# Node windows: sixteen fixed partitions, a shorter row load and the matching fit test

A Trainium2 kernel in raw Bass, reviewed for correctness before it was run.

## The reference

~~~python
import numpy as np
import jax
import jax.numpy as jnp
def _softmax(x, axis=-1):
    return jax.nn.softmax(x, axis=axis)
def _gelu(x):
    return jax.nn.gelu(x, approximate=True)
def _silu(x):
    return jax.nn.silu(x)
def _sigmoid(x):
    return jax.nn.sigmoid(x)
def _layernorm(x, axis=-1, eps=1e-05):
    m = jnp.mean(x, axis=axis, keepdims=True)
    v = jnp.var(x, axis=axis, keepdims=True)
    return (x - m) / jnp.sqrt(v + eps)
def _scatter_add(tgt, idx, src, axis=0):
    return tgt.at[idx].add(src)
def _segment_sum(src, seg, n):
    return jax.ops.segment_sum(src, seg, n)
kernel_name = 'mk_gnn_resnorm_d1_gnn_r32_035ac2'
def setup_inputs(seed: int=0):
    np.random.seed(seed)
    _w = jnp.asarray
    def _rec_inputs():
        import jax
        import jax.numpy as jnp
        _gk = jax.random.key(seed)
        x = -0.000202 + 1 * jax.random.normal(jax.random.fold_in(_gk, 1), (50000, 128), jnp.float32)
        src = jax.random.randint(jax.random.fold_in(_gk, 2), (25000,), 0, 50000, jnp.int32)
        dst = jax.random.randint(jax.random.fold_in(_gk, 3), (25000,), 0, 50000, jnp.int32)
        _o = jnp.argsort(dst, stable=True)
        src = src[_o]
        dst = dst[_o]
        edge_weight = jax.random.uniform(jax.random.fold_in(_gk, 12), (25000,), jnp.float32, 0.0, 0.999998)
        return (x, src, dst, edge_weight)
    x, src, dst, edge_weight = _rec_inputs()
    def _L0_gnn_setup():
        import jax, jax.numpy as jnp
        import numpy as np
        N, E, H = (50000, 25000, 128)
        LN_EPS = 1e-05
        def layer_norm(x, gamma, beta):
            mu = jnp.mean(x, axis=-1, keepdims=True)
            var = jnp.mean((x - mu) ** 2, axis=-1, keepdims=True)
            return (x - mu) * jax.lax.rsqrt(var + LN_EPS) * gamma + beta
        key = jax.random.key(seed)
        ks = jax.random.split(key, 8)
        sc = 1.0 / np.sqrt(2 * H)
        return {'x': jax.random.normal(ks[0], (N, H), dtype=jnp.float32), 'edge_index': jax.random.randint(ks[1], (2, E), 0, N, dtype=jnp.int64), 'edge_weights': jax.random.uniform(ks[2], (E,), dtype=jnp.float32), 'msg_w': jax.random.normal(ks[3], (2 * H, H), dtype=jnp.float32) * sc, 'msg_b': jnp.zeros((H,), jnp.float32), 'msg_g': jnp.ones((H,), jnp.float32), 'msg_beta': jnp.zeros((H,), jnp.float32), 'upd_w': jax.random.normal(ks[4], (2 * H, H), dtype=jnp.float32) * sc, 'upd_b': jnp.zeros((H,), jnp.float32), 'upd_g': jnp.ones((H,), jnp.float32), 'upd_beta': jnp.zeros((H,), jnp.float32), 'gate_w': jax.random.normal(ks[5], (H, 1), dtype=jnp.float32) / np.sqrt(H), 'gate_b': jnp.zeros((1,), jnp.float32)}
    _L0_gnn_all = _L0_gnn_setup()
    _L0_gnn_in = {k: v for k, v in _L0_gnn_all.items() if k in ('msg_w', 'msg_b', 'msg_g', 'msg_beta', 'upd_w', 'upd_b', 'upd_g', 'upd_beta', 'gate_w', 'gate_b')}
    del _L0_gnn_all
    return {'x': x, 'src': src, 'dst': dst, 'edge_weight': edge_weight, 'L0_gnn_msg_w': _L0_gnn_in['msg_w'], 'L0_gnn_msg_b': _L0_gnn_in['msg_b'], 'L0_gnn_msg_g': _L0_gnn_in['msg_g'], 'L0_gnn_msg_beta': _L0_gnn_in['msg_beta'], 'L0_gnn_upd_w': _L0_gnn_in['upd_w'], 'L0_gnn_upd_b': _L0_gnn_in['upd_b'], 'L0_gnn_upd_g': _L0_gnn_in['upd_g'], 'L0_gnn_upd_beta': _L0_gnn_in['upd_beta'], 'L0_gnn_gate_w': _L0_gnn_in['gate_w'], 'L0_gnn_gate_b': _L0_gnn_in['gate_b']}
def reference(x, src, dst, edge_weight, L0_gnn_msg_w, L0_gnn_msg_b, L0_gnn_msg_g, L0_gnn_msg_beta, L0_gnn_upd_w, L0_gnn_upd_b, L0_gnn_upd_g, L0_gnn_upd_beta, L0_gnn_gate_w, L0_gnn_gate_b):
    import jax
    import jax.numpy as jnp
    def _L0_gnn_ref(x, edge_index, edge_weights, msg_w, msg_b, msg_g, msg_beta, upd_w, upd_b, upd_g, upd_beta, gate_w, gate_b):
        import jax, jax.numpy as jnp
        import numpy as np
        N, E, H = (50000, 25000, 128)
        LN_EPS = 1e-05
        def layer_norm(x, gamma, beta):
            mu = jnp.mean(x, axis=-1, keepdims=True)
            var = jnp.mean((x - mu) ** 2, axis=-1, keepdims=True)
            return (x - mu) * jax.lax.rsqrt(var + LN_EPS) * gamma + beta
        num_nodes = x.shape[0]
        src, dst = (edge_index[0], edge_index[1])
        em = jnp.concatenate([x[src], x[dst]], axis=-1)
        em = jax.nn.relu(layer_norm(em @ msg_w + msg_b, msg_g, msg_beta))
        em = em * edge_weights[:, None]
        msgs = jax.ops.segment_sum(em, dst, num_segments=num_nodes)
        counts = jax.ops.segment_sum(jnp.ones((src.shape[0], 1), x.dtype), dst, num_segments=num_nodes)
        valid = (counts > 0).astype(x.dtype)
        messages = msgs / (counts + 1e-08) * valid
        gate = jax.nn.sigmoid(x @ gate_w + gate_b)
        combined = jnp.concatenate([x, messages], axis=-1)
        h_new = jax.nn.relu(layer_norm(combined @ upd_w + upd_b, upd_g, upd_beta))
        return gate * h_new + (1.0 - gate) * x
    edge_index = jnp.stack([src, dst])
    x = _layernorm(x + _L0_gnn_ref(x, edge_index, edge_weight, L0_gnn_msg_w, L0_gnn_msg_b, L0_gnn_msg_g, L0_gnn_msg_beta, L0_gnn_upd_w, L0_gnn_upd_b, L0_gnn_upd_g, L0_gnn_upd_beta, L0_gnn_gate_w, L0_gnn_gate_b), axis=-1)
    return x
_drawn_inputs = setup_inputs
def setup_inputs(seed=0):
    import zlib
    import numpy as np
    out = dict(_drawn_inputs(seed))
    spreads = {'L0_gnn_msg_b': (0.0, 0.8),
     'L0_gnn_msg_g': (1.0, 0.6),
     'L0_gnn_msg_beta': (0.0, 0.8),
     'L0_gnn_upd_b': (0.0, 0.1),
     'L0_gnn_upd_g': (1.0, 0.2),
     'L0_gnn_upd_beta': (0.0, 0.298)}
    factors = {}
    for name, (base, spread) in spreads.items():
        noise = np.random.default_rng([zlib.crc32(name.encode()), seed]).standard_normal(out[name].shape)
        drawn = base * np.exp(spread * noise) if base else spread * noise
        out[name] = jnp.asarray(drawn.astype(out[name].dtype))
    for name, factor in factors.items():
        out[name] = (out[name] * factor).astype(out[name].dtype)
    return out
~~~

## The kernel before

This version passed the check below.

Parts that the change does not touch are left out, as marked.

~~~python
from contextlib import ExitStack
import concourse.bass as bass
import numpy as np
from concourse import mybir
ALU = mybir.AluOpType
ACT = mybir.ActivationFunctionType
AX = mybir.AxisListType
F32 = mybir.dt.float32
I32 = mybir.dt.int32
BF16 = mybir.dt.bfloat16
P = 128
T = 4
LN_EPS = 1e-05
COUNT_EPS = 1e-08
REACH = 9
HALF = P // 2
SPAN = (T - 1) * HALF + P
FAR = float(1 << 20)
ALWAYS = float(1 << 60)
LN_EXP_SET = 6
HEAD = 2
SLOTS = 4
ROW = P + 1
def tiles(ap):
    return ap.rearrange("p (t h) -> p t h", h=P)
class Step:
    def __init__(self, c, m=None, unroll=1):
        self.c, self.m, self.unroll = c, m, unroll
    def back(self, n):
        return Step(self.c - n, self.m, self.unroll)
    def over(self, n):
        return Step(self.c // n, self.m, self.unroll // n if self.m is not None else 1)
    def at(self, a=1, b=0):
        return a * self.c + b if self.m is None else self.m * (a * self.unroll) + (a * self.c + b)
    def inside(self, low, high):
        return self.m is not None or low <= self.c < high
def const_columns(wt):
    sizes = [P, P, T * P, 2 * T * P, 2 * T, 2, wt // T, 3, 1, T]
    return [sum(sizes[:i]) for i in range(len(sizes) + 1)]
def gnn_kernel(nc, x, src, dst, edge_weight, msg_w, msg_b, msg_g, msg_beta,
               upd_w, upd_b, upd_g, upd_beta, gate_w, gate_b, consts, out):
    N, H = x.shape
    E, = src.shape
    ET = -(-E // P)
    EG = -(-ET // T)
    assert H == P and ET == EG * T and P < ET <= 2 * P
    BN = T * P
    NB = -(-N // BN)
    NK = NB // 2
    assert NB == 2 * NK and NK == EG and EG % 2 == 1
    WT = NB * T
    LAST = N - BN
    assert 2 * E == N
    EDGE0 = -(-(T - 1) * HALF // P) * P
    PAD0 = EDGE0 + EG * BN
    MSG0 = PAD0 + -(-SPAN // P) * P
    C_IDENT, C_IOTA, C_PLACE, C_BOUND, C_BOUNDC, C_TBASE, C_BASE, C_PART, C_LIMIT, C_WIN, C_END = const_columns(WT)
    with ExitStack() as ctx:
        def sb(name, shape, dt=F32):
            return ctx.enter_context(nc.sbuf_tensor(name, shape, dt))
        def psum(name):
            return ctx.enter_context(nc.psum_tensor(name, [P, 512], F32))
        def sem(name):
            return ctx.enter_context(nc.semaphore(name))
        rows_dram = nc.dram_tensor("rows_scratch", [MSG0 + NB * BN, ROW], F32, kind="Internal").ap()
        const_in = sb("const_in", [P, C_END])
        ident = const_in[:, C_IDENT:C_IDENT + P]
        iota_row = const_in[:, C_IOTA:C_IOTA + P]
        iota_block = const_in[:, C_PLACE:C_PLACE + BN]
        block_base = const_in[:, C_BASE:C_BASE + NB]
        ones = sb("ones", [P, P])
        ones_bf = sb("ones_bf", [P, P], BF16)
        weights = sb("weights", [P, 4, P])
        w_src, w_dst, u_msg = weights[:, 0], weights[:, 1], weights[:, 3]
        u_x_gate = sb("u_x_gate", [P, ROW])
        msg_bias = sb("msg_bias", [P, T, P], BF16)
        columns = sb("columns", [P, 4])
        gate_bias = sb("gate_bias", [P, 1])
        gather_idx = sb("gather_idx", [P, EG, 2 * T], I32)
        dst_col = sb("dst_col", [P, ET])
        weight_col = sb("weight_col", [P, ET])
        start_row = sb("start_row", [1, P], I32)
        idx_slot = [sb(f"idx_slot{s}", [P, 2 * T], I32) for s in range(2)]
        pair_rows = [sb(f"pair_rows{s}", [P, 2 * T * P]) for s in range(SLOTS)]
        xsT = [sb(f"xsT{s}", [P, 512]) for s in range(2)]
        xdT = [sb(f"xdT{s}", [P, 512]) for s in range(2)]
# ... lines 87 to 93 left out
        x_rows = [sb(f"x_rows{s}", [P, 512]) for s in range(4)]
        window = [sb(f"window{s}", [P, T * ROW]) for s in range(4)]
        xT = [sb(f"xT{s}", [P, 512]) for s in range(2)]
        onehot = [sb(f"onehot{s}", [P, 512]) for s in range(2)]
# ... lines 98 to 120 left out
        ps_u = ctx.enter_context(nc.psum_tensor("ps_u", [P, 1024], F32))
# ... lines 122 to 157 left out
        starts = sb("starts", [P, 2 * T])
        ends = sb("ends", [P, T])
        block_start = sb("block_start", [P, 1])
        general = sb("general", [P, 1])
        general_i = sb("general_i", [P, 1], I32)
# ... lines 163 to 185 left out
        x_loaded = [walk_sem(f"x_loaded{s}") for s in range(4)]
        win_loaded = [walk_sem(f"win_loaded{s}") for s in range(4)]
        out_stored = [walk_sem(f"out_stored{s}") for s in range(2)]
        src_in, dst_in, z_done, zn_back, mup_done = (
# ... lines 190 to 236 left out
        def restart(eng, n):
            meet(eng, 2 * n - 1)
            if eng is nc.sync:
                for s in walk_sems:
                    eng.sem_clear(s)
            meet(eng, 2 * n)
        def is_general(eng):
            eng.wait_ge(starts_ready, 1)
            return eng.If(eng.value_load(general_i[0:1, 0:1], min_val=0, max_val=1) > 0)
        block = ctx.enter_context(nc.Block())
        @block.sync
        def _(sp):
            full, over = ET - P - 1, E - (ET - 1) * P
            by_tile = dst[0:(ET - 1) * P].rearrange("(t q) -> t q", q=P)
            before = dst[P - REACH:P - REACH + (ET - 2) * P].rearrange("(t q) -> t q", q=P)[:, 0:REACH]
            after = dst[P:(ET - 1) * P].rearrange("(t q) -> t q", q=P)[:, 0:REACH]
            def row(v, a, n):
                return v[a:a + n].rearrange("(a q) -> a q", a=1)
            def spread(v, buffer, semaphore):
                v2 = v[0:(ET - 1) * P].rearrange("(t q) -> t q", q=P)
                sp.dma_start(buffer[:, 0, :], v2[0:P]).then_inc(semaphore, 16)
                sp.dma_start(buffer[0:full, 1, :], v2[P:]).then_inc(semaphore, 16)
                sp.dma_start(buffer[full:full + 1, 1, 0:over], row(v, (ET - 1) * P, over)).then_inc(semaphore, 16)
            sp.dma_start(const_in[:], consts).then_inc(consts_loaded, 16)
            sp.wait_ge(pads_ready, 4)
            spread(src, src_i, keys_loaded)
            spread(dst, halo_i[:, :, REACH:REACH + P], keys_loaded)
            with nc.allow_non_contiguous_dma(reason="a word for each tile"):
                for a, b in ((next_i[:, 0:1], after[0:P, 0:1]),
                             (next_i[0:full - 1, 1:2], after[P:, 0:1]),
                             (next_i[full - 1:full, 1:2], row(dst, (ET - 1) * P, 1)),
                             (halo_i[1:P, 0, 0:REACH], before[0:P - 1]),
                             (halo_i[0:full, 1, 0:REACH], before[P - 1:]),
                             (halo_i[full:full + 1, 1, 0:REACH], row(dst, (ET - 1) * P - REACH, REACH)),
                             (halo_i[:, 0, REACH + P:], after[0:P]),
                             (halo_i[0:full - 1, 1, REACH + P:], after[P:]),
                             (halo_i[full - 1:full, 1, REACH + P:], row(dst, (ET - 1) * P, REACH))):
                    sp.dma_start(a, b).then_inc(edges_loaded, 16)
            spread(edge_weight, weight_f, edges_loaded)
            sp.wait_ge(params_ready, 1)
            pads = [*range(0, EDGE0, P), *range(PAD0, MSG0, P)]
            for a in pads:
                sp.dma_start(rows_dram[a:a + P, :], pad_rows[:]).then_inc(pads_stored, 16)
            sp.wait_ge(pads_stored, 16 * len(pads))
            def block_rows(t, q, half=None):
                first_row = LAST if isinstance(q, int) and q == NB - 1 else q * BN
                if half is None:
                    return t[bass.ds(first_row, BN), :].rearrange("(j p) h -> p j h", p=P)
                return t[bass.ds(first_row + half * (BN // 2), BN // 2), :].rearrange("(j p) h -> p j h", p=P)
            def load_x(k, b):
                slot = 2 * (k.c % 2) + b
                wait(sp, y_ready, k.at(2, b - 3))
                sp.dma_start(tiles(x_rows[slot][:]), block_rows(x, k.at(2, b))).then_inc(x_loaded[slot], 16)
            def window_start(k, b):
                return sp.value_load(start_row[0:1, bass.ds(k.at(2, b), 1)], min_val=0, max_val=MSG0 - SPAN)
            def pair_ready(k):
                wait(sp, u_done, k.at(4, -4))
                if k.m is None:
                    for s in range(2):
                        sp.wait_ge(rows_stored[s], 16 * ((min(k.c + 2, EG) + 1 - s) // 2))
                else:
                    later = k.back(-1)
                    sp.wait_ge(rows_stored[later.c % 2], later.over(2).at(16, 16))
            def load_window(k, b, at):
                slot = 2 * (k.c % 2) + b
                for i in range(2):
                    sp.dma_start(window[slot][1:P, :].rearrange("p (a i h) -> p i a h", i=2, h=ROW)[:, i],
                                 rows_dram[bass.ds(at + i * HALF, 2 * P), :].rearrange(
                                     "(a p) h -> p a h", p=P)[0:P - 1]).then_inc(win_loaded[slot], 16)
            def load_node_rows(k, b):
                slot = 2 * (k.c % 2) + b
                for i in range(2):
                    sp.dma_start(window[slot][:].rearrange("p (i a h) -> p i a h", i=2, h=ROW)[:, i],
                                 block_rows(rows_dram[MSG0:], k.at(2, b), i)).then_inc(win_loaded[slot], 16)
            def store_out(k, b):
                q = k.at(2, b)
                sp.wait_ge(out_ready, k.at(2, b + 1))
                if isinstance(q, int) and q == NB - 1:
                    sp.wait_ge(out_stored[0], 16 * NK)
                sp.dma_start(block_rows(out, q), tiles(out_rows[b][:])).then_inc(out_stored[b], 16)
            def store_rows(g):
                sp.wait_ge(rows_ready, g.at(1, 1))
                sp.dma_start(rows_dram[bass.ds(g.at(BN, EDGE0), BN), :].rearrange("(j p) h -> p j h", p=P),
                             msg_rows[g.c % 2][:].rearrange("p (j h) -> p j h", h=ROW)).then_inc(
                                 rows_stored[g.c % 2], 16)
            def step(at, by_window=True):
                node(load_x, at, 2, 1)
                node(store_out, at, 4, 0)
                edge(store_rows, at, 0)
                k = at.back(1)
                here = k.inside(0, NK)
                if here and by_window:
                    starts_at = [window_start(k, b) for b in range(2)]
                node(load_x, at, 1, 0)
                node(store_out, at, 4, 1)
                if here:
                    pair_ready(k)
                    for b in range(2):
                        if by_window:
                            load_window(k, b, starts_at[b])
                        else:
                            load_node_rows(k, b)
            def sum_by_node():
                for s in range(2):
                    sp.wait_ge(rows_stored[s], 16 * ((EG + 1 - s) // 2))
                sp.sem_inc(sums_stored, 16)
                sp.sem_inc(group_summed, 1)
                sp.sem_inc(sums_read, 1)
                with sp.Fori(0, NB) as q:
                    with sp.Fori(0, EG) as g:
                        sp.wait_ge(group_summed, q * EG + g + 1)
                        sp.dma_start(window[0][:].rearrange("p (j h) -> p j h", h=ROW),
                                     rows_dram[bass.ds(g * BN + EDGE0, BN), :].rearrange(
                                         "(j p) h -> p j h", p=P)).then_inc(group_loaded, 16)
                    sp.wait_ge(sums_ready, q + 1)
                    sp.dma_start(rows_dram[bass.ds(q * BN + MSG0, BN), :].rearrange("(j p) h -> p j h", p=P),
                                 msg_rows[0][:].rearrange("p (j h) -> p j h", h=ROW)).then_inc(sums_stored, 16)
                sp.wait_ge(sums_stored, 16 * (NB + 1))
            def head():
                for g in range(HEAD):
                    store_rows(Step(g))
            head()
            with is_general(sp):
                for s in range(2):
                    sp.wait_ge(rows_stored[s], 16)
                restart(sp, 1)
                all_edges(sp, store_rows)
                sum_by_node()
                restart(sp, 2)
                head()
                walk(sp, lambda at: step(at, by_window=False), 4)
            with sp.Else():
                walk(sp, step, 4)
            for s in range(2):
                sp.wait_ge(out_stored[s], 16 * NK)
# ... lines 372 to 547 left out
        def _(pe):
# ... lines 549 to 568 left out
            def general_and_starts():
                pe.wait_ge(odd_ready, 1)
                nc.tensor.matmul(ps_u[:, 1023:1024], ones[:], odd_sum[:], start=True, stop=True).then_inc(odd_done, 1)
                pe.wait_ge(block_starts_ready, 1)
                nc.tensor.transpose(ps_t[0:1, 0:P], block_start[:], ident).then_inc(starts_T, 1)
            def bias(bank, rows):
                nc.tensor.matmul(bank, ones_bf[:], rows[:].rearrange("p t h -> p (t h)"),
# ... lines 576 to 609 left out
            def x_transposes(k, b):
                slot = 2 * (k.c % 2) + b
                pe.wait_ge(x_loaded[slot], k.over(2).at(16, 16))
                wait(pe, xT_ready, k.at(2, b))
                for j in range(T):
                    last = nc.tensor.transpose(tile(ps_x, j), tile(x_rows[slot], j), ident)
                last.then_inc(x_in, 1)
            def update(k, b, a):
                slot = 2 * (k.c % 2) + b
                if a == 0:
                    pe.wait_ge(xT_ready, k.at(2, b + 1))
                    pe.wait_ge(hot_ready, k.at(2, b + 1))
                wait(pe, un_ready, k.at(4, 2 * b - 1 + a))
                for j in (2 * a, 2 * a + 1):
                    nc.tensor.matmul(u_tile(j, ROW), tile(xT[b], j), u_x_gate[:], start=True, stop=False,
                                     skip_group_check=True)
                    last = nc.tensor.matmul(u_tile(j, P), tile(onehot[b], j),
                                            window[slot][:, j * ROW:j * ROW + P], start=False, stop=True,
                                            skip_group_check=True)
                last.then_inc(u_done, 1)
# ... lines 630 to 672 left out
            def step(at):
                node(back_transposes, at, 4, 0)
                edge(dst_transposes, at, 0)
                edge(message_update, at, 1)
                edge(src_transposes, at, 0)
                node(first_update, at, 3, 0)
                node(update_transposes, at, 4, 1)
                node(other_update, at, 3, 0)
                node(x_transposes, at, 3, 1)
                edge(message, at, 0)
                node(back_transposes, at, 4, 1)
                node(first_update, at, 3, 1)
                node(update_transposes, at, 3, 0)
                node(other_update, at, 3, 1)
                node(x_transposes, at, 2, 0)
                edge(message_transposes, at, 0)
            def sum_by_node():
                banks = (ps_t[:], xT[0][:]), (ps_x[:, 0:T], xT[0][:, 0:T])
                with pe.Fori(0, NB) as q:
                    pe.wait_ge(sums_read, q + 1)
                    for bank, zeros in banks:
                        nc.tensor.matmul(bank, ones[:], zeros, start=True, stop=False, skip_group_check=True)
                    with pe.Fori(0, EG) as g:
                        pe.wait_ge(group_hot, q * EG + g + 1)
                        for i in range(T):
                            for j in range(T):
                                nc.tensor.matmul(tile(ps_t, j), tile(sum_hot[i], j),
                                                 window[0][:, i * ROW:i * ROW + P],
                                                 start=False, stop=False, skip_group_check=True)
                                last = nc.tensor.matmul(ps_x[:, j:j + 1], tile(sum_hot[i], j), ones[:, 0:1],
                                                        start=False, stop=False, skip_group_check=True)
                        last.then_inc(group_summed, 1)
                    for bank, zeros in banks:
                        last = nc.tensor.matmul(bank, ones[:], zeros, start=False, stop=True, skip_group_check=True)
                    last.then_inc(block_summed, 1)
            head((mean_weights, general_and_starts))
            with is_general(pe):
                restart(pe, 1)
                for c in range(2):
                    last = nc.tensor.transpose(ps_u[:, c * P:(c + 1) * P], weight_f[:, c, :], ident)
                last.then_inc(weight_T, 1)
                all_edges(pe, general_edge)
                pe.wait_ge(zeros_ready, 1)
                sum_by_node()
                restart(pe, 2)
                head()
            walk(pe, step, 4, unroll=SLOTS)
        @block.vector
        def _(dve):
            links = [0]
            def link(instruction):
                links[0] += 1
                instruction.then_inc(setup_chain, 1)
                dve.wait_ge(setup_chain, links[0])
            v = nc.vector
            v.memset(halo_i[:], int(FAR)).then_inc(pads_ready, 1)
            v.memset(next_i[:], int(FAR)).then_inc(pads_ready, 1)
            v.memset(src_i[:], 0).then_inc(pads_ready, 1)
            v.memset(weight_f[:], 0.0).then_inc(pads_ready, 1)
            v.memset(ones[:], 1.0)
            v.memset(ones_bf[:], 1.0)
            v.memset(pad_rows[:, 0:P], 0.0)
            v.memset(pad_rows[:, P:ROW], FAR)
            v.memset(count_side[0][:], 1.0)
            v.memset(count_side[1][:], 0.0)
            for s in range(4):
                v.memset(window[s][0:1, :].rearrange("p (j h) -> p j h", h=ROW)[:, :, P:ROW], ALWAYS)
            dve.wait_ge(pads_ready, 4)
            dve.wait_ge(keys_loaded, 16 * 6)
            here = halo[:, :, REACH:REACH + P]
            v.tensor_copy(src_f[:], src_i[:]).then_inc(table_in, 1)
            link(v.tensor_copy(here, halo_i[:, :, REACH:REACH + P]))
            v.scalar_tensor_tensor(dst_idx_f[:], here, FAR, here, ALU.is_lt, ALU.mult).then_inc(table_in, 1)
            v.tensor_copy(first[:], halo[:, :, REACH:REACH + 1].rearrange("p c a -> p (c a)")).then_inc(table_in, 1)
            for i in range(2):
                dve.wait_ge(table_T, i + 1)
                v.tensor_copy(gather_idx[:, :, i * T:(i + 1) * T],
                              (ps_t[:, 0:ET], ps_u[:, 512:512 + ET])[i].rearrange("p (g t) -> p g t", t=T)).then_inc(
                                  idx_ready, 1)
            dve.wait_ge(loaded, 16 * 10)
            dve.wait_ge(consts_loaded, 16)
            v.tensor_reduce(bias_mean[:], bias_in[:], AX.X, ALU.add)
            link(v.tensor_reduce(w_mean[:], weights[:], AX.X, ALU.add))
            v.tensor_scalar(bias_mean[:], bias_mean[:], -1.0 / P, None, ALU.mult)
            link(v.tensor_scalar(w_mean[:], w_mean[:], -1.0 / P, None, ALU.mult))
            v.tensor_scalar(gate_bias[:], gate_b_in[:], -1.0, None, ALU.mult)
            v.tensor_scalar(bias_left[:, 0], bias_in[:, 0], bias_mean[:, 0:1], None, ALU.add)
            link(v.tensor_scalar(upd_bias[:], bias_in[:, 1], bias_mean[:, 1:2], None, ALU.add))
            for s in range(4):
                v.tensor_copy(window[s][0:1, :].rearrange("p (j h) -> p j h", h=ROW)[:, :, 0:P],
                              upd_bias[0:1].unsqueeze(1).to_broadcast([1, T, P]))
            for i, centred in enumerate((w_src, w_dst, u_x_gate[:, 0:P], u_msg)):
                last = v.tensor_scalar(centred, weights[:, i], w_mean[:, i:i + 1], None, ALU.add)
            link(last)
            for i in range(3):
                link(v.tensor_copy(bias_part[:, i], bias_left[:, i]))
                if i < 2:
                    link(v.tensor_tensor(bias_left[:, i + 1], bias_left[:, i], bias_part[:, i], ALU.subtract))
            mask = [const_in[:, C_PART + i:C_PART + i + 1] for i in range(3)]
            link(v.tensor_scalar(bias_sum[:, 0], bias_part[:, 0], mask[0], None, ALU.mult))
            for i in (1, 2):
                link(v.scalar_tensor_tensor(bias_sum[:, i], bias_part[:, i], mask[i], bias_sum[:, i - 1],
                                            ALU.mult, ALU.add))
            v.tensor_copy(msg_bias[:], bias_sum[:, 2].unsqueeze(1).to_broadcast([P, T, P])).then_inc(params_ready, 1)
            dve.wait_ge(edges_loaded, 16 * 12)
            v.tensor_copy(first_next[:], next_i[:])
            v.tensor_copy(sel_rhs[:, :, 0:P], here)
            v.tensor_copy(sel_rhs[:, :, P:ROW], const_in[:, C_TBASE:C_TBASE + 2].unsqueeze(2))
            link(v.memset(first[0:1, 0:1], -1.0))
            bound = const_in[:, C_BOUND:C_BOUND + 2 * T * P]
            for c in range(2):
                last = v.tensor_scalar(sel[:, c], bound, first_next[:, c:c + 1], None, ALU.is_le)
            link(last)
            for c in range(2):
                last = v.scalar_tensor_tensor(sel[:, c], bound, first[:, c:c + 1], sel[:, c], ALU.is_gt, ALU.mult)
            last.then_inc(sel_ready, 1)
            v.tensor_copy(halo[:, :, 0:REACH], halo_i[:, :, 0:REACH])
            link(v.tensor_copy(halo[:, :, REACH + P:], halo_i[:, :, REACH + P:]))
            def equal(d):
                return v.tensor_tensor(same[d % 3][:, :, 0:P + d], halo[:, :, REACH - d:REACH + P],
                                       halo[:, :, REACH:REACH + P + d], ALU.is_equal).then_inc(count_chain, 1)
            equal(1)
            for d in range(1, REACH + 1):
                if d < REACH:
                    wait(dve, count_chain, 3 * d - 3)
                    equal(d + 1)
                for side, at in enumerate((d, 0)):
                    dve.wait_ge(count_chain, max(1, 3 * d - 3 + side))
                    v.tensor_tensor(count_side[side][:], count_side[side][:], same[d % 3][:, :, at:at + P],
                                    ALU.add).then_inc(count_chain, 1)
            dve.wait_ge(count_chain, 3 * REACH)
            link(v.tensor_tensor(count[:], count_side[0][:], count_side[1][:], ALU.add))
            link(v.tensor_scalar(recip[:], count[:], COUNT_EPS, None, ALU.add))
            link(v.reciprocal(recip[:], recip[:]))
            link(v.scalar_tensor_tensor(recip[:], count[:], 0.0, recip[:], ALU.is_gt, ALU.mult))
            v.tensor_tensor(mean_weight[:], weight_f[:], recip[:], ALU.mult).then_inc(table_in, 1)
            def windows():
                dve.wait_ge(table_T, 4)
                v.tensor_copy(dst_col[:], ps_u[:, 0:ET])
                link(v.tensor_copy(weight_col[:], ps_u[:, 256:256 + ET]))
                v.tensor_tensor(odd[:, 0], here, halo[:, :, REACH + 1:REACH + 1 + P], ALU.is_gt)
                link(v.tensor_tensor(odd[:, 1], here, halo[:, :, 2 * REACH:2 * REACH + P], ALU.is_equal))
                v.memset(odd[:, 2], 0.0)
                link(v.scalar_tensor_tensor(odd[:, 1], here, FAR, odd[:, 1], ALU.is_lt, ALU.mult))
                dve.wait_ge(sel_done, 1)
                for n in range(2 * T):
                    last = v.tensor_scalar(fine_out[:, n], sel_out(n)[:, 0:P],
                                           const_in[:, C_BOUNDC + n:C_BOUNDC + n + 1], None, ALU.is_lt, ALU.add,
                                           accum_out=fine[:, n:n + 1])
                link(last)
                for n in range(2 * T):
                    last = v.tensor_tensor(starts[:, n:n + 1], sel_out(n)[:, P:ROW], fine[:, n:n + 1], ALU.add)
                link(last)
                steps = const_in[:, C_WIN:C_WIN + T]
                v.tensor_tensor(ends[:], starts[:, T:2 * T], steps, ALU.subtract)
                link(v.tensor_tensor(starts[:, 0:T], starts[:, 0:T], steps, ALU.subtract))
                link(v.tensor_reduce(block_start[:], starts[:, 0:T], AX.X, ALU.min))
                link(v.tensor_scalar(ends[:], ends[:], float(P - 1), block_start[:], ALU.subtract, ALU.is_gt))
                v.tensor_copy(odd[0:NB, 2, 0, 0:T], ends[0:NB])
                link(v.tensor_tensor(odd[0:NB, 2, 1, 0:1], block_start[0:NB], const_in[0:NB, C_LIMIT:C_LIMIT + 1],
                                     ALU.is_gt))
                v.tensor_reduce(odd_sum[:], odd[:].rearrange("p a b c -> p (a b c)"), AX.X, ALU.add).then_inc(
                    odd_ready, 1)
                v.tensor_scalar(block_start[:], block_start[:], float(EDGE0), None, ALU.add).then_inc(
                    block_starts_ready, 1)
            def general_and_starts():
                dve.wait_ge(odd_done, 1)
                link(v.tensor_scalar(general[:], ps_u[:, 1023:1024], 1.0, None, ALU.min))
                v.tensor_copy(general_i[:], general[:])
                dve.wait_ge(starts_T, 1)
                v.tensor_copy(start_row[:], ps_t[0:1, 0:P]).then_inc(starts_ready, 1)
            def by_row(column):
                return column.unsqueeze(2).to_broadcast([P, T, P])
            def z_norm(g):
                dve.wait_ge(z_rstd_ready, g.at(1, 1))
                wait(dve, zn_back, g.at(1, -1))
                v.tensor_tensor(tiles(zn[g.c % 2][:]), tiles(ps_z[:]), by_row(z_rstd[:]), ALU.mult).then_inc(
                    zn_ready, 1)
            def rows(g):
                dve.wait_ge(mup_done, g.at(1, 1))
                wait(dve, rows_stored[g.c % 2], g.over(2).at(16))
                r = msg_rows[g.c % 2][:].rearrange("p (j h) -> p j h", h=ROW)
                v.tensor_tensor(r[:, :, 0:P], tiles(ps_z[:]), by_row(weight_col[:, bass.ds(g.at(T), T)]), ALU.mult)
                v.tensor_copy(r[:, :, P:ROW], dst_col[:, bass.ds(g.at(T), T)].unsqueeze(2)).then_inc(rows_ready, 1)
            def one_hots(k, b):
                slot = 2 * (k.c % 2) + b
                dve.wait_ge(win_loaded[slot], k.over(2).at(32, 32))
                wait(dve, u_done, k.at(4, 2 * b - 2))
                w = window[slot][:].rearrange("p (j h) -> p j h", h=ROW)
                v.scalar_tensor_tensor(tiles(onehot[b][:]), w[:, :, P:ROW].to_broadcast([P, T, P]),
                                       block_base[:, bass.ds(k.at(2, b), 1)], tiles(iota_block),
                                       ALU.subtract, ALU.is_equal).then_inc(hot_ready, 1)
            def residual(k, b):
                gates = gate_small[b]
                dve.wait_ge(gate_chain, k.at(4, 2 * b + 2))
                v.scalar_tensor_tensor(gates[:, 2], gates[:, 1], 2.0, gates[:, 1], ALU.add, ALU.mult).then_inc(
                    y_chain, 1)
                dve.wait_ge(h_back, k.at(2, b + 1))
                for j in range(T):
                    cols = slice(j * P, (j + 1) * P)
                    last = v.scalar_tensor_tensor(y[b][:, cols], ps_h[:, cols], gates[:, 1, j:j + 1],
                                                  x_rows[2 * (k.c % 2) + b][:, cols], ALU.mult, ALU.add)
                last.then_inc(y_ready, 1)
            def y_halves(k, b):
                dve.wait_ge(y_ready, k.at(2, b + 1))
                for j in range(T):
                    last = v.bn_stats(y_stats[b][:, j], y[b][:, j * P:(j + 1) * P])
                last.then_inc(y_chain, 1)
            def small_sums(y_block, gate_block):
                if gate_block is not None:
                    n, c = gate_block
                    dve.wait_ge(gate_exp_ready, n.at(2, c + 1))
                    v.tensor_scalar(gate_small[c][:, 0], gate_exp[c][:], 2.0, 1.0, ALU.mult, ALU.add).then_inc(
                        gate_chain, 1)
                if y_block is not None:
                    k, b = y_block
                    stats, small = y_stats[b], y_small[b]
                    dve.wait_ge(y_chain, k.at(8, 4 * b + 2))
                    v.tensor_tensor(small[:, 0], stats[:, :, 1], stats[:, :, 4], ALU.subtract)
                    v.scalar_tensor_tensor(small[:, 1], gate_small[b][:, 2], P * LN_EPS / 4, stats[:, :, 2],
                                           ALU.mult, ALU.add).then_inc(y_chain, 1)
                if gate_block is not None:
                    dve.wait_ge(gate_chain, n.at(4, 2 * c + 1))
                    v.reciprocal(gate_small[c][:, 1], gate_small[c][:, 0]).then_inc(gate_chain, 1)
# ... lines 897 to 909 left out
            def result(k, b):
# ... lines 911 to 913 left out
                for j in range(T):
                    cols = slice(j * P, (j + 1) * P)
                    last = v.tensor_scalar(out_rows[b][:, cols], y[b][:, cols], y_small[b][:, 5, j:j + 1],
                                           y_rstd[b][:, j:j + 1], ALU.subtract, ALU.mult)
                last.then_inc(out_ready, 1)
            def whole_edge(g):
# ... lines 920 to 943 left out
            def sum_by_node():
                v.memset(xT[0][:], 0.0).then_inc(zeros_ready, 1)
                for j in range(T):
                    last = v.tensor_scalar(iota_block[0:1, j * P:(j + 1) * P], iota_row[0:1, :], float(j * P), None,
                                           ALU.add)
                link(last)
                for j in range(T):
                    v.tensor_scalar(block_nodes[:, j * P:(j + 1) * P], iota_row, float(j * P), None, ALU.add)
                    last = v.tensor_scalar(node_col[:, j:j + 1], const_in[:, C_TBASE:C_TBASE + 1], 1.0 / P,
                                           float(j * P), ALU.mult, ALU.add)
                last.then_inc(sum_chain, 1)
                with dve.Fori(0, NB) as q:
                    with dve.Fori(0, EG) as g:
                        dve.wait_ge(sum_chain, 5 * q + 1)
                        dve.wait_ge(group_loaded, q * (16 * EG) + g * 16 + 16)
                        for i in range(T):
                            last = v.tensor_scalar(sum_hot[i][:], block_nodes[:],
                                                   window[0][:, i * ROW + P:(i + 1) * ROW], None, ALU.is_equal)
                        last.then_inc(group_hot, 1)
                    dve.wait_ge(block_summed, q + 1)
# ... lines 964 to 968 left out
                    v.scalar_tensor_tensor(node_recip[:, 2], ps_x[:, 0:T], 0.0, node_recip[:, 1],
                                           ALU.is_gt, ALU.mult).then_inc(sum_chain, 1)
                    dve.wait_ge(sum_chain, 5 * q + 4)
                    r = msg_rows[0][:].rearrange("p (j h) -> p j h", h=ROW)
# ... lines 973 to 977 left out
                    v.tensor_copy(r[:, :, P:ROW], node_col[:].unsqueeze(2)).then_inc(sums_ready, 1)
                    v.tensor_scalar(block_nodes[:], block_nodes[:], float(BN), None, ALU.add).then_inc(sum_chain, 1)
                    dve.wait_ge(sums_ready, q + 1)
                    v.tensor_scalar(node_col[:], node_col[:], float(BN), None, ALU.add).then_inc(sum_chain, 1)
            head((windows, general_and_starts))
            with is_general(dve):
                restart(dve, 1)
                dve.wait_ge(weight_T, 1)
                link(v.tensor_copy(weight_col[:], ps_u[:, 0:ET]))
                all_edges(dve, whole_edge)
                sum_by_node()
# ... lines 989 to 991 left out
def constants(n_nodes):
# ... lines 993 to 1004 left out
    pair = np.arange(P) // 2
    limit = np.where(pair + 2 >= blocks // 2, float(n_nodes), (pair + 2) * T * P - SPAN)
    c[:, at[0]:at[1]] = np.eye(P)
    c[:, at[1]:at[2]] = rows[None, :]
# ... lines 1009 to 1018 left out
_INS = ["x", "src", "dst", "edge_weight", "L0_gnn_msg_w", "L0_gnn_msg_b", "L0_gnn_msg_g", "L0_gnn_msg_beta",
        "L0_gnn_upd_w", "L0_gnn_upd_b", "L0_gnn_upd_g", "L0_gnn_upd_beta", "L0_gnn_gate_w", "L0_gnn_gate_b"]
def kernel(**inputs):
# ... lines 1022 to 1027 left out
    for name, a in given:
        arrays[f"in_{name}"] = a
        args.append(nc.dram_tensor(f"in_{name}", a.shape, mybir.dt.from_np(a.dtype), kind="ExternalInput").ap())
    args.append(nc.dram_tensor("out_0", inputs["x"].shape, F32, kind="ExternalOutput").ap())
# ... lines 1032 to 1035 left out
~~~

## The change

Each node window kept one fixed partition for the update bias and loaded 127 message rows, a count that does not split over the DMA engines. The change reserves the first `FIXED = 16` partitions: partition 0 keeps the bias and the `ALWAYS` key, and partitions 1 to 15 hold zeros with the `FAR` key so that they select no node. Each load then covers 112 partitions, which divides by 16. The test that sends a graph to the general path is tightened to 112 rows to match.

~~~diff
--- before.py
+++ after.py
@@ -16,8 +16,9 @@
 HALF = P // 2
 SPAN = (T - 1) * HALF + P
 FAR = float(1 << 20)
 ALWAYS = float(1 << 60)
+FIXED = 16
 LN_EXP_SET = 6
 HEAD = 2
 SLOTS = 4
 ROW = P + 1
@@ -299,11 +300,11 @@
                     sp.wait_ge(rows_stored[later.c % 2], later.over(2).at(16, 16))
             def load_window(k, b, at):
                 slot = 2 * (k.c % 2) + b
                 for i in range(2):
-                    sp.dma_start(window[slot][1:P, :].rearrange("p (a i h) -> p i a h", i=2, h=ROW)[:, i],
+                    sp.dma_start(window[slot][FIXED:P, :].rearrange("p (a i h) -> p i a h", i=2, h=ROW)[:, i],
                                  rows_dram[bass.ds(at + i * HALF, 2 * P), :].rearrange(
-                                     "(a p) h -> p a h", p=P)[0:P - 1]).then_inc(win_loaded[slot], 16)
+                                     "(a p) h -> p a h", p=P)[0:P - FIXED]).then_inc(win_loaded[slot], 16)
             def load_node_rows(k, b):
                 slot = 2 * (k.c % 2) + b
                 for i in range(2):
                     sp.dma_start(window[slot][:].rearrange("p (i a h) -> p i a h", i=2, h=ROW)[:, i],
@@ -735,8 +736,10 @@
             v.memset(pad_rows[:, P:ROW], FAR)
             v.memset(count_side[0][:], 1.0)
             v.memset(count_side[1][:], 0.0)
             for s in range(4):
+                v.memset(window[s][0:FIXED, :], 0.0)
+                v.memset(window[s][0:FIXED, :].rearrange("p (j h) -> p j h", h=ROW)[:, :, P:ROW], FAR)
                 v.memset(window[s][0:1, :].rearrange("p (j h) -> p j h", h=ROW)[:, :, P:ROW], ALWAYS)
             dve.wait_ge(pads_ready, 4)
             dve.wait_ge(keys_loaded, 16 * 6)
             here = halo[:, :, REACH:REACH + P]
@@ -826,9 +829,9 @@
                 steps = const_in[:, C_WIN:C_WIN + T]
                 v.tensor_tensor(ends[:], starts[:, T:2 * T], steps, ALU.subtract)
                 link(v.tensor_tensor(starts[:, 0:T], starts[:, 0:T], steps, ALU.subtract))
                 link(v.tensor_reduce(block_start[:], starts[:, 0:T], AX.X, ALU.min))
-                link(v.tensor_scalar(ends[:], ends[:], float(P - 1), block_start[:], ALU.subtract, ALU.is_gt))
+                link(v.tensor_scalar(ends[:], ends[:], float(P - FIXED), block_start[:], ALU.subtract, ALU.is_gt))
                 v.tensor_copy(odd[0:NB, 2, 0, 0:T], ends[0:NB])
                 link(v.tensor_tensor(odd[0:NB, 2, 1, 0:1], block_start[0:NB], const_in[0:NB, C_LIMIT:C_LIMIT + 1],
                                      ALU.is_gt))
                 v.tensor_reduce(odd_sum[:], odd[:].rearrange("p a b c -> p (a b c)"), AX.X, ALU.add).then_inc(
~~~

## The check

The check is the build for the chip, then a run in the instruction-level simulator with its race detector on. The run must end, and the outputs must be finite and agree with the reference within bounds. The ways it can end:

A. it passes
B. a data race: two accesses to the same memory (SBUF, PSUM or DRAM) that nothing orders, a PSUM bank conflict among them
C. a semaphore race: a wait that different increments can meet, or an increment or clear that is not ordered with a wait and can change what the wait sees
D. deadlock or hang: instructions wait on each other for ever, whether the build finds the cycle, the simulator stops, or the run times out
E. NaN or inf turns up in an output or on the way
F. wrong values: finite, but they differ from the reference by more than the check allows
G. a read of memory that was never written or still holds another tile's data, or an access out of bounds
H. the build refuses the kernel: no space, an operand or instruction that the hardware rules do not allow, or a check of the builder such as low-precision accumulation
I. the chip stops the program with an error

## The review, before the run

**Load geometry: safe.** `window[slot][FIXED:P, :]`, split and indexed by `i`, is [112, 2, 129]. The source `[0:P - FIXED]` is also [112, 2, 129]. Row `at + 64*j + p` lands in partition `p + 16`. The source span still ends at or below `at + 320`, and `max_val=MSG0 - SPAN` is unchanged. By the Trainium skill's DMA page, 127 partitions go to one engine and 112 to sixteen, so the gain is real.

**Semaphore counts: safe.** There are still two DMAs of 16 per load, and `one_hots` waits for `k.over(2).at(32, 32)`. Slot reuse is still held by `wait(sp, u_done, k.at(4, -4))`. The rows read are a subset of the old ones, so the `rows_stored` waits and `C_LIMIT` still cover them.

**Fit test: consistent.** Tile j holds offsets 0 to 111, so its exclusive end may lie at most 112 past the start. `float(P - FIXED)` with `is_gt` says exactly that. A tile expects 64 edges with a deviation near 8. The slack falls from 63 to 48, about three deviations over a four-tile block. Over 98 blocks there is perhaps a one in six chance of entering the general path, which is slow but should be correct. That path reloads all 128 partitions in `load_node_rows`, so the fixed rows do not hurt it.

**Values: safe.** `FAR - block_base` is at least about 999,000, far above the 0 to 511 of `iota_block`, so partitions 1 to 15 give a zero one-hot. Their data columns are zero, so the matmul over all 128 partitions sees no unwritten bytes. Partition 0 still ends with `ALWAYS` and later receives `upd_bias`. That later copy comes after many `link` waits.

**Cross-engine order: safe.** The window DMA writes only partitions 16 and up. PE reads the fixed partitions after `hot_ready`, which DVE raises long after the memsets.

**Least trusted: the three memsets.** For each window, DVE now issues, with no increment or wait between them:

- `v.memset(window[s][0:FIXED, :], 0.0)`, which writes partitions 0–15, all 516 columns;
- the `FAR` memset, which writes columns 128, 257, 386 and 515 of the same 16 partitions;
- the `ALWAYS` memset, which writes those four columns of partition 0.

The second rewrites 64 words of the first, and the third rewrites four words of both. These are write-after-write pairs ordered only by the queue. The next DVE wait that covers them comes after all the windows are set.

The Trainium skill's VectorE page says the drain between DVE operations is no data-visibility fence, and measures stale same-engine reads. It does not measure write after write, so the kernel's own habits have to decide.

Those habits point to the detector wanting a wait or an explicit drain for every conflict between two DVE operations:

- `sum_by_node` puts `dve.wait_ge(sums_ready, q + 1)` between the copy that reads `node_col` and the update that writes it. Both are DVE operations, and the wait serves only that write after read.
- `equal(d + 1)` waits on `count_chain` before it reuses one of three `same` buffers, which only DVE touches in the code shown.
- `pad_rows` is set by two memsets over disjoint columns, `0:P` and `P:ROW`.
- The old window setup also used disjoint columns: keys by memset, bias by copy.

No unordered overlapping DVE pair is visible in the version that passed. The new group is the first. If the detector counts a DVE write as open until a semaphore is observed, it reports the `FAR` memset against the zero memset at the start of the run. The remedy would be disjoint regions or a `link` between the stages. If queue order is enough for two writes, nothing else found here fails.

Chances: A 0.31, B 0.60, C 0.01, D 0.03, E 0.01, F 0.02, G 0.01, H 0.01, I 0.00.

Forecast: B

## The result

The version failed with a data race.

~~~text
RaceCondition: Single-core race (core 0)
WRITE(window0) without proper synchronization with prior op WRITE(window0) which is DVE instruction #11, but this WRITE is only synchronized with DVE instructions through #0.
Prior Instruction I-5419 : DVE Memset out=[dt.float32@window0_set:[[516, 16], [1, 516]]] mode=Const constant=0 
Current Instruction I-5420 : DVE Memset out=[dt.float32@window0_set+128:[[516, 16], [129, 4]]] mode=Const constant=1233125376 
~~~

## The repair

A later version passed the same check. Against the failing version:

~~~diff
--- before.py
+++ after.py
@@ -731,20 +731,21 @@
             v.memset(src_i[:], 0).then_inc(pads_ready, 1)
             v.memset(weight_f[:], 0.0).then_inc(pads_ready, 1)
             v.memset(ones[:], 1.0)
             v.memset(ones_bf[:], 1.0)
             v.memset(pad_rows[:, 0:P], 0.0)
             v.memset(pad_rows[:, P:ROW], FAR)
             v.memset(count_side[0][:], 1.0)
             v.memset(count_side[1][:], 0.0)
             for s in range(4):
-                v.memset(window[s][0:FIXED, :], 0.0)
-                v.memset(window[s][0:FIXED, :].rearrange("p (j h) -> p j h", h=ROW)[:, :, P:ROW], FAR)
+                last = v.memset(window[s][0:FIXED, :], 0.0)
+            link(last)
+            for s in range(4):
                 v.memset(window[s][0:1, :].rearrange("p (j h) -> p j h", h=ROW)[:, :, P:ROW], ALWAYS)
             dve.wait_ge(pads_ready, 4)
             dve.wait_ge(keys_loaded, 16 * 6)
             here = halo[:, :, REACH:REACH + P]
             v.tensor_copy(src_f[:], src_i[:]).then_inc(table_in, 1)
             link(v.tensor_copy(here, halo_i[:, :, REACH:REACH + P]))
             v.scalar_tensor_tensor(dst_idx_f[:], here, FAR, here, ALU.is_lt, ALU.mult).then_inc(table_in, 1)
             v.tensor_copy(first[:], halo[:, :, REACH:REACH + 1].rearrange("p c a -> p (c a)")).then_inc(table_in, 1)
             for i in range(2):
~~~

## Why

**Fault.** The change sets up each window with three DVE memsets, and nothing waits between them:

- `v.memset(window[s][0:FIXED, :], 0.0)` writes partitions 0 to 15, all 516 columns.
- The `FAR` memset on `[:, :, P:ROW]` of the same partitions writes columns 128, 257, 386 and 515.
- The `ALWAYS` memset writes those four columns of partition 0.

The second overlaps the first in 64 words. The third overlaps both in four words.

**How the message arises.** Ten DVE memsets stand before the loop: `halo_i`, `next_i`, `src_i`, `weight_f`, `ones`, `ones_bf`, two on `pad_rows` and two on `count_side`. The zero memset of `window[0]` is therefore the eleventh, the message's "DVE instruction #11". Its printed pattern, `[[516, 16], [1, 516]]`, is the whole 16-partition region.

The current instruction writes `window0_set+128:[[516, 16], [129, 4]]`, the key columns. Its constant 1233125376 is 0x49800000, the fp32 pattern of 2^20, which is `FAR`. DVE has not waited on any semaphore at that point, so the checker says the write is "only synchronized with DVE instructions through #0". The first wait in the code, `dve.wait_ge(pads_ready, 4)`, comes after all four windows, and its four increments belong to the first four memsets.

The old code had only the `ALWAYS` memset there. Its later `upd_bias` copy writes columns `0:P`, which are disjoint from the key columns. The new zero memset is what made later writes overlap an open one.

**Repair.** Two edits act together:

- The `FAR` memset is dropped. This removes the reported pair, and the `FAR` and `ALWAYS` pair with it.
- `link(last)` after the four zero memsets makes DVE wait before any `ALWAYS` memset. The linked one is the fourteenth DVE instruction. The passing run shows that the checker takes a wait on it to cover the three zero memsets queued before it.

This is a cure and not a silencer: the remaining overlap is ordered by a real increment and wait. Splitting the loop in two spends one wait instead of four; it is not what removes the race.

**Why dropping `FAR` is safe.** Partitions 1 to 15 now carry key 0, which can equal an `iota_block` entry in the first block. `update` multiplies the one-hot by `window[slot][:, j * ROW:j * ROW + P]`, the data columns alone, and those are zero in these partitions. A match adds zero, so `FAR` was redundant.

The shorter DMA, the `P - FIXED` source rows and the tightened fit test are untouched by the repair and stand in the version that passed. They have no part in the fault.

**Not settled.** Only one race is printed, so whether the checker would also have reported `ALWAYS` over the zeros is not run. By the same rule it should. Keeping `FAR` with a `link` after each stage is not run either.

## On a chip

Nothing shown settles it: the Trainium skill's VectorE page measures stale same-engine reads after a write with no semaphore, but not two overlapping writes. If the zero write did land after the `ALWAYS` write, partition 0 would lose its key and nodes would miss the update bias; for the reported pair, a `FAR` lost in partitions 1 to 15 would do no harm, since by the code those partitions hold zero data.

## The review in hindsight

The forecast was right, and it named the pair the checker printed: "it reports the `FAR` memset against the zero memset at the start of the run".

The deciding step was to list the exact columns each of the three memsets writes and to see that no wait lies between them. The second was to read the checker's demands off the version that had passed: the wait on `sums_ready` between two DVE operations on `node_col`, and the `pad_rows` memsets kept to disjoint columns. That separated what the skill page measures (read after write) from what the checker might require (write after write).

One thing was within reach and not drawn out. The review states both that the `FAR` key gives a zero one-hot and that "Their data columns are zero". The second alone makes the first unnecessary, so the `FAR` memset could simply go, as the repair shows. This did not affect the forecast.

## What to carry to other kernels

When a change initialises a buffer with a broad fill and then overwrites part of it, list the exact regions and look for a wait between the two instructions, even when both run on one engine. The race checker counted two overlapping Vector writes as unordered when neither a wait that covers the earlier one nor an explicit drain stood between them. The repair that passed here put all the fills first, with one increment and wait after the last; disjoint regions are another remedy to consider. Also ask whether each overlapping write is needed: here a key that only selected data already zero could be dropped.
